# A change to a kernel

A Trainium2 kernel in raw Bass. Each change is traced through the code before it is run; then its result is given, and at the end why.

## The inputs

From the reference program:

~~~python
kernel_name = 'mk_decoder_preln_d4_seqx_r4_610c40'
~~~

The reference program's inputs, by name, type and shape:

~~~text
x: float32 [8, 256, 256]
ctx_1024: float32 [8, 256, 256]
mask_Bx1xSxS2_ik0: int32 [8, 1, 256, 256]
mask_Bx1xS2_ik0: int32 [8, 1, 256]
mask_BxS2_bk1: bool [8, 256]
L0_attn_in_proj_w: float32 [4864, 256]
L0_attn_in_proj_b: float32 [4864]
L0_attn_conv_w: float32 [2304, 4]
L0_attn_dt_bias: float32 [32]
L0_attn_A_log: float32 [32]
L0_attn_L: float32 [32, 15]
L0_attn_D: float32 [32]
L0_attn_norm_w: float32 [2048]
L0_attn_out_proj_w: float32 [256, 2048]
L0_attn_out_proj_b: float32 [256]
L0_xattn_Wq: float32 [256, 256]
L0_xattn_bq: float32 [256]
L0_xattn_Wk: float32 [256, 256]
L0_xattn_bk: float32 [256]
L0_xattn_Wv: float32 [256, 256]
L0_xattn_bv: float32 [256]
L0_xattn_Wo: float32 [256, 256]
L0_xattn_bo: float32 [256]
L0_ffn_gate_w: float32 [8, 256]
L0_ffn_gate_b: float32 [8]
L0_ffn_w1: float32 [8, 256, 256]
L0_ffn_b1: float32 [8, 256]
L0_ffn_w3: float32 [8, 256, 256]
L0_ffn_b3: float32 [8, 256]
L0_ffn_w2: float32 [8, 256, 256]
L0_ffn_b2: float32 [8, 256]
L0_ffn_ws1: float32 [512, 256]
L0_ffn_bs1: float32 [512]
L0_ffn_ws3: float32 [512, 256]
L0_ffn_bs3: float32 [512]
L0_ffn_ws2: float32 [256, 512]
L0_ffn_bs2: float32 [256]
L1_attn_Wq: float32 [256, 256]
L1_attn_Wk: float32 [256, 256]
L1_attn_Wv: float32 [256, 256]
L1_attn_Wo: float32 [256, 256]
L1_attn_bo: float32 [256]
L1_attn_w: float32 [16]
L1_attn_v: float32 [16]
L1_xattn_Wv: float32 [256, 256]
L1_xattn_Wk: float32 [256, 256]
L1_xattn_Wq: float32 [256, 256]
L1_xattn_Wo: float32 [256, 256]
L1_xattn_bo: float32 [256]
L1_ffn_w_gate: float32 [768, 256]
L1_ffn_w_up: float32 [768, 256]
L1_ffn_w_down: float32 [256, 768]
L2_attn_A: float32 [64]
L2_attn_B: float32 [64, 256]
L2_attn_C: float32 [256, 64]
L2_attn_D: float32 [256]
L2_attn_log_dt: float32 [256]
L2_ffn_switch_w: float32 [256, 8]
L2_ffn_switch_b: float32 [8]
L2_ffn_w1: float32 [8, 256, 1024]
L2_ffn_b1: float32 [8, 1024]
L2_ffn_w2: float32 [8, 1024, 256]
L2_ffn_b2: float32 [8, 256]
L3_attn_Wq: float32 [256, 256]
L3_attn_bq: float32 [256]
L3_attn_Wk: float32 [256, 256]
L3_attn_bk: float32 [256]
L3_attn_Wv: float32 [256, 256]
L3_attn_bv: float32 [256]
L3_attn_gamma: float32 [256]
L3_attn_beta: float32 [256]
L3_xattn_Wq: float32 [256, 512]
L3_xattn_Wkv: float32 [256, 1024]
L3_xattn_Wo: float32 [512, 256]
L3_xattn_ln_x_g: float32 [256]
L3_xattn_ln_x_b: float32 [256]
L3_xattn_ln_l_g: float32 [256]
L3_xattn_ln_l_b: float32 [256]
L3_xattn_ln_o_g: float32 [256]
L3_xattn_ln_o_b: float32 [256]
L3_ffn_gate_w: float32 [8, 256]
L3_ffn_we_gate: float32 [8, 256, 256]
L3_ffn_we_up: float32 [8, 256, 256]
L3_ffn_we_down: float32 [8, 256, 256]
L3_ffn_ws_gate: float32 [512, 256]
L3_ffn_ws_up: float32 [512, 256]
L3_ffn_ws_down: float32 [256, 512]
~~~

## The kernel

This version passes the check below. Parts that the changes do not touch are left out, as marked.

~~~python
from contextlib import ExitStack
import math
import numpy as np
import concourse.bass as bass
from concourse import mybir
P = 128
B, T, D = 8, 256, 256
N = B * T
NT = N // P
KD = D // P
TB = T // P
BLK = 512
NBLK = N // BLK
# ... lines 14 to 21 left out
ROWS = 8
# ... lines 23 to 26 left out
        self.nc, self.tag, self.ctx, self.by_name = nc, tag, ExitStack(), {}
# ... lines 28 to 37 left out
class Ring:
    def __init__(self, sig, name, bufs):
        self.filled, self.emptied, self.bufs = sig(name + "_filled"), sig(name + "_emptied"), bufs
        self.n_in = self.n_out = 0
    def claim(self, eng):
        if self.n_in >= len(self.bufs):
            eng.wait_ge(self.emptied, self.n_in - len(self.bufs) + 1)
        self.n_in += 1
        return self.bufs[(self.n_in - 1) % len(self.bufs)]
    def fill(self, ins):
        ins.then_inc(self.filled, 1)
    def take(self, eng):
        self.n_out += 1
        eng.wait_ge(self.filled, self.n_out)
        return self.bufs[(self.n_out - 1) % len(self.bufs)]
    def empty(self, ins):
        ins.then_inc(self.emptied, 1)
# ... lines 55 to 57 left out
    def link(self, ins):
        self.n += 1
        ins.then_inc(self.sem, 1)
        self.eng.wait_ge(self.sem, self.n)
class Core:
    def __init__(self, nc, ctx, dram):
        self.nc, self.dram = nc, dram
        sb = lambda name, shape, dt=F32: ctx.enter_context(nc.sbuf_tensor(name, shape, dt))
        self.x = sb("x_res", [P, NT, D])
        self.ctx = sb("ctx_tok", [P, NT, D])
        self.ctxT = sb("ctx_feat", [P, KD, N])
        self.xT = sb("x_feat", [P, KD, N])
        self.ident = sb("ident", [P, P])
        self.scattered = ctx.enter_context(nc.semaphore("rows_scattered"))
# ... lines 72 to 77 stand in the diff
    def tiles(self, stack, tag):
        return lambda name, shape, dt=F32: stack.enter_context(self.nc.sbuf_tensor(f"{tag}_{name}", shape, dt))
    def load(self, tag, pairs):
        nc, sig = self.nc, Signals(self.nc, tag)
        with nc.Block() as block:
            @block.sync
            def _(sp):
                for dst, src in pairs[0::2]:
                    sp.dma_start(dst, src).then_inc(sig("loaded_sp"), 16)
                sp.wait_ge(sig("loaded_sp"), 16 * len(pairs[0::2]))
            @block.scalar
            def _(act):
                for dst, src in pairs[1::2]:
                    act.dma_start(dst, src).then_inc(sig("loaded_act"), 16)
                if len(pairs) > 1:
                    act.wait_ge(sig("loaded_act"), 16 * len(pairs[1::2]))
        sig.clear()
        sig.close()
def transpose_tokens(c, tag, src, dstT):
    nc = c.nc
    sig = Signals(nc, tag)
# ... lines 99 to 116 left out
def normalise(c, tag, src, dst=None, dstT=None, gain=None, shift=None, eps=1e-5, loads=(), also=None):
    nc = c.nc
    sig = Signals(nc, tag)
    with ExitStack() as stack:
        sb = c.tiles(stack, tag)
# ... lines 122 to 126 left out
        with nc.Block() as block:
# ... lines 128 to 174 left out
            def _(act):
                if also is not None:
                    for n in range(NBLK):
                        for k in range(KD):
                            act.wait_ge(sig("also_turned"), KD * n + k + 1)
                            nc.scalar.activation(also[1][:, k, n * BLK:(n + 1) * BLK], c.banks[2 * n + k][:], ACT.Copy).then_inc(sig("also_taken"), 1)
                act.wait_ge(sig("var_eps"), 1)
                nc.scalar.activation(rstd[:, :, 1], rstd[:, :, 0], ACT.Sqrt).then_inc(sig("std"), 1)
                if dstT is not None:
                    for n in range(NBLK):
                        for k in range(KD):
                            act.wait_ge(sig("transposed"), KD * n + k + 1)
                            out, bank = dstT[:, k, n * BLK:(n + 1) * BLK], c.banks[2 * n + k]
                            if gain is None:
                                nc.scalar.activation(out, bank[:], ACT.Copy)
                            else:
# ... lines 191 to 197 stand in the diff
    UP, DOWN = KINDS * KD * F, F // P * D
    ROW = w[f"{tag}_w"].shape[2]
    act_fn = ACT.Silu if gated else ACT.Gelu_apprx_tanh
    NW, NX, W1 = 4, 10, D + 1
    with ExitStack() as stack:
        sb = c.tiles(stack, tag)
        xn = sb("xn", [P, top, NT, W1])
# ... lines 205 to 214 left out
        n_tiles, upto, before = sb("n_tiles", [P, R]), sb("upto", [P, R]), sb("before", [P, R])
# ... lines 216 to 224 left out
        xsT = [sb(f"xsT{i}", [P, KD, P]) for i in range(3)]
        gt = [sb(f"gt{i}", [P, M, P]) for i in range(2)] if gated else None
# ... lines 227 to 232 stand in the diff
            pairs += [(gate_b[:], w[f"{tag}_gate_b"].rearrange("(a n) -> a n", a=1).to_broadcast([P, R]))]
        if shared:
            s_up, s_down = sb("s_up", [P, KINDS, KD, shared]), sb("s_down", [P, SM, D])
            s_gt, s_lin = ([sb(f"{n}{i}", [P, BLK]) for i in range(2)] for n in ("s_gt", "s_lin"))
# ... lines 237 to 241 left out
        sig = Signals(nc, tag)
# ... lines 243 to 247 left out
        EARLY, MID, LATE = ([0, 1], [2], [3]) if shared else ([], [], [])
        FIRST = len(EARLY) * SM * KINDS
        MID_RISE = {2 + 2 * q: q for q in range(len(MID) * SM * KINDS)}
# ... lines 251 to 255 left out
        with nc.Block() as block:
            t_ring = Ring(sig, "t", c.banks[0:2])
            r_ring = Ring(sig, "r", c.banks[2:5])
# ... lines 259 to 269 left out
            def _(sp):
                for to, come_from in pairs:
                    sp.dma_start(to, come_from).then_inc(sig("loaded_sp"), 16)
                sp.wait_ge(sig("zeros"), 1)
                whole = xs_rows.rearrange("(p a) d -> p (a d)", p=P)
# ... lines 275 to 280 stand in the diff
                    if s >= NW:
                        sp.wait_ge(sig("fell"), s - NW + 1)
# ... lines 283 to 298 left out
            def _(pe):
                mm = nc.tensor.matmul
# ... lines 301 to 328 left out
                def rise(s):
                    pe.wait_ge(sig("xsT"), s + 1)
                    pe.wait_ge(sig(f"wt{s % NW}"), 16 * (s // NW + 1))
                    for q in range(KINDS * M):
                        kind, m = divmod(q, M)
# ... lines 334 to 338 left out
                        if q % 4 == 3:
                            r_ring.fill(last)
                def fall(s):
                    pe.wait_ge(sig("h"), M * (s + 1))
                    bank = y_ring.claim(pe)
# ... lines 344 to 349 stand in the diff
                        pe.wait_ge(sig("normed"), n + 1)
                        for k in range(KD):
                            bank = t_ring.claim(pe)
# ... lines 353 to 355 left out
                    if n:
                        pe.wait_ge(t_ring.emptied, KD * n)
                        for t in range(4 * n - 4, 4 * n):
                            for k in range(KD):
                                last = mm(logits[:, t, :], c.xT[:, k, t * P:(t + 1) * P], gate[:, k, :], start=(k == 0), stop=(k == KD - 1))
                last.then_inc(sig("logits"), 1)
# ... lines 362 to 367 stand in the diff
                for j in range(1, NT + 1):
                    last = mm(counts[:, j * R:], tri16[:, 1, :], flat[:, 0:(NT + 1 - j) * R], start=False, stop=(j == NT))
                last.then_inc(sig("counted"), 1)
                if shared:
                    rise_shared(0, range(1, SM))
                for q, n in enumerate(EARLY):
                    if q:
                        rise_shared(n)
# ... lines 376 to 381 stand in the diff
                        turn(s + 1)
                    rise(s)
                    if s in MID_RISE:
                        n, q = divmod(MID_RISE[s], SM * KINDS)
                        rise_unit(MID[n], *divmod(q, KINDS))
                    if s:
                        fall(s - 1)
                    if s in MID_FALL:
# ... lines 390 to 395 stand in the diff
            @block.scalar
            def _(act):
                a = nc.scalar.activation
                def rise_shared(q):
                    for m in range(SM):
# ... lines 401 to 408 left out
                        act.wait_ge(r_ring.emptied, r_ring.n_out)
# ... lines 410 to 413 left out
                def mid_unit(s):
                    q = MID_RISE[s]
                    m, kind = divmod(q, KINDS)
# ... lines 417 to 419 left out
                    act.wait_ge(r_ring.filled, at + 1)
                    act.wait_ge(r_ring.emptied, at)
                    to, fn = (s_gt, act_fn) if kind == 0 else (s_lin, ACT.Identity)
                    a(to[i % 2][:], r_ring.bufs[at % 3][:], fn, bias=s_b[:, kind, m % SM:m % SM + 1] if biases else 0.0).then_inc(r_ring.emptied, 1)
                    if kind == 1:
                        act.wait_ge(r_ring.emptied, at + 1)
# ... lines 426 to 428 left out
                for n in range(NBLK):
                    if 2 <= n + 1 < NBLK:
                        root(n + 1)
# ... lines 432 to 439 stand in the diff
                    bank = t_ring.take(act)
                    if s >= 3:
                        act.wait_ge(y_ring.filled, fall_in_y(s - 3) + 1)
                    t_ring.empty(a(xsT[s % 3][:], bank[:, 0:D].rearrange("p (k t) -> p k t", k=KD), ACT.Copy))
                    act.wait_ge(t_ring.emptied, t_ring.n_out)
# ... lines 445 to 447 left out
                for s in range(S):
                    if gated and s + 1 < S:
                        take_turned(s + 1)
                    if gated:
# ... lines 452 to 456 left out
                        if biases:
                            for m in range(M):
                                a(gt[s % 2][:, m, :], bank[:, m * P:(m + 1) * P], act_fn, bias=bias_of(s % NW, 0, m)).then_inc(sig("gt"), 1)
                        else:
                            a(gt[s % 2][:].rearrange("p m t -> p (m t)"), bank[:, 0:M * P], act_fn).then_inc(sig("gt"), M)
                        if s in MID_RISE:
                            mid_unit(s)
                    else:
                        for m in range(M):
                            if m % 4 == 0:
                                bank = r_ring.take(act)
                            if s >= 2 and m == 0:
                                act.wait_ge(y_ring.filled, s - 1)
                            a(h[s % 2][:, m, :], bank[:, m % 4 * P:(m % 4 + 1) * P], act_fn, bias=bias_of(s % NW, 0, m)).then_inc(sig("h"), 1)
# ... lines 471 to 477 stand in the diff
                    rise_shared(len(EARLY + MID) + q)
            @block.gpsimd
            def _(pool):
                nc.gpsimd.memset(zeros[:], 0.0).then_inc(sig("zeros"), 1)
                if top > 1:
                    for n in range(NBLK):
                        pool.wait_ge(sig("normed"), n + 1)
                        nc.gpsimd.tensor_copy(xn[:, 1, 4 * n:4 * n + 4, 0:D], xn[:, 0, 4 * n:4 * n + 4, 0:D]).then_inc(sig("copied"), 1)
                    pool.wait_ge(sig("copied"), NBLK)
# ... lines 487 to 510 left out
            def _(dve):
                ch = Chain(dve, sig("dve_chain"))
                v = nc.vector
                for n in range(NBLK + 1):
                    if n < NBLK:
                        ts = range(4 * n, 4 * n + 4)
# ... lines 517 to 532 left out
                v.tensor_copy(tri16[:], tri[:]).then_inc(sig("tri16"), 1)
                v.tensor_copy(xn[:, :, :, D:W1], row_ids[:].unsqueeze(3)).then_inc(sig("numbered"), 1)
# ... lines 535 to 540 stand in the diff
                else:
                    ch.link(v.tensor_copy(prob[:], logits))
                ch.link(v.tensor_reduce(best[:, 0, :], prob[:], AX.X, ALU.max))
                v.tensor_tensor(prob[:], prob[:], bc(best[:, 0, :]), ALU.subtract).then_inc(sig("centred"), 1)
# ... lines 545 to 593 left out
                def add_shared(n, js=range(4)):
# ... lines 595 to 597 left out
                    if biases and j == 3:
                        dve.wait_ge(y_ring.emptied, y_ring.n_out)
# ... lines 600 to 603 left out
                for q, n in enumerate(EARLY):
                    if q + 1 < len(EARLY):
# ... lines 606 to 615 stand in the diff
                if not gated:
                    take_turned(0)
                for s in range(S + 1):
                    if s < S:
                        if gated:
                            dve.wait_ge(sig("gt"), M * (s + 1))
                            if s >= 2:
                                dve.wait_ge(y_ring.filled, fall_in_y(s - 2) + 1)
# ... lines 624 to 635 left out
                    if s:
# ... lines 637 to 642 left out
                        if biases:
                            ins = v.tensor_tensor(ys[j % 4][:], bank, down_b(j % NW), ALU.add)
# ... lines 645 to 656 left out
                def combine(t):
                    dve.wait_ge(sig(f"loaded_back{t // 4}"), 16 * top)
# ... lines 659 to 667 left out
        sig.clear()
        sig.close()
# ... lines 670 to 676 stand in the diff
    nc, w = c.nc, c.dram
    NK, C = KT * P, H * DV
    causal = kind == "decay"
# ... lines 680 to 683 left out
    G = P // (rows * twins)
# ... lines 685 to 687 left out
    else:
        items = [(G * m + g, [(t, 0, NK)]) for m in range(H // G) for t in range(TB) for g in range(G)]
    n, S = len(items), len(items[0][1])
    W = sum(nk for _, _, nk in items[0][1])
# ... lines 692 to 701 stand in the diff
    turned = [(kind_, 0, i) for kind_, i in in_order if kind_ != "k"]
    for u in range(steps + LA):
        own = [("p", (u - LA) * G + d) for d in range(G)] if u >= LA else []
        turned += own[:G // 2] + [(kind_, r_, i) for r_, kind_, i in (units_at(u) if u < steps else []) if kind_ != "k"] + own[G // 2:]
    turn_index = {key: i for i, key in enumerate(turned)}
    n_emptied = {key: sum(by_dve(other) == by_dve(key) for other in turned[:i + 1]) for i, key in enumerate(turned)}
# ... lines 708 to 714 stand in the diff
        s_sb = [sb(f"s{i}", [P, W]) for i in range(NSB)]
        p_sb = [sb(f"p{i}", [P, W]) for i in range(NP)]
# ... lines 717 to 719 left out
        bias = [sb(f"bias{i}", [P, TB if kind == "pairs" else 1, NK]) for i in range(2)]
# ... lines 721 to 804 left out
        sig = Signals(nc, tag)
        with nc.Fori(0, B // ROWS) as turn:
            with nc.Block() as block:
# ... lines 808 to 810 left out
                t_emptied = lambda key: sig("t_emptied_dve" if by_dve(key) else "t_emptied_act")
                t_bank = lambda key: t_banks[turn_index[key] % 2]
# ... lines 813 to 819 stand in the diff
                    x_, c_ = xb[r % 2], cb[r % 2]
                    return (c_, i) if kind == "pairs" else (x_, i) if kind == "decay" else ((c_, i) if i < TB else (x_, i - TB))
# ... lines 822 to 825 left out
                def _(sp):
                    for r in range(ROWS if kind != "decay" else 0):
                        if r >= 2:
                            sp.wait_ge(sig("bias"), r - 1)
                        if kind == "pairs":
# ... lines 831 to 836 stand in the diff
                        i = turn_index[key]
                        if i >= 2:
                            pe.wait_ge(t_emptied(turned[i - 2]), n_emptied[turned[i - 2]])
                        return t_bank(key)
                    def project(r, what, i):
# ... lines 842 to 848 left out
                        if what == "k":
                            done = K_UNITS * r + i
                            if done:
                                pe.wait_ge(sig("k_taken"), done)
                            outs = r - 2 + (i >= K_EARLY)
# ... lines 854 to 860 stand in the diff
                                                            src[:, k, :], start=(k == 0), stop=(k == KD - 1))
# ... lines 862 to 868 stand in the diff
                            last.then_inc(t_filled, 1)
                    def output(r):
                        if r:
                            pe.wait_ge(sig("out_read"), r)
                        pe.wait_ge(sig("k_taken"), K_UNITS * min(ROWS, r + 2) + (K_EARLY if r + 2 < ROWS else 0))
# ... lines 874 to 893 left out
                    def transposes(j):
                        bank = claim(("p", j))
                        pe.wait_ge(sig("divided"), j + 1)
                        for b in range(W // P):
                            to = b if causal or twins == 1 else b % 2 * 2 + b // 2
                            last = nc.tensor.transpose(bank[:, to * P:(to + 1) * P], p_sb[j % NP][:, b * P:(b + 1) * P], c.ident[:])
                        last.then_inc(t_filled, 1)
                    def weigh(u):
# ... lines 902 to 906 left out
                        for kt in range(KT):
                            for d in range(G):
# ... lines 909 to 918 left out
                                last = nc.tensor.matmul(out, v[r % 2][:, kt, e * C + pair * DS:e * C + (pair + 1) * DS], come_from,
# ... lines 920 to 926 stand in the diff
                        own = range((u - LA) * G, (u - LA + 1) * G) if LA <= u < steps + LA else []
                        for j in own[:G // 2]:
# ... lines 929 to 934 left out
                        if 0 <= u < steps:
# ... lines 936 to 942 stand in the diff
                            if step == 0:
# ... lines 944 to 949 stand in the diff
                    output(ROWS - 1)
                @block.scalar
                def _(act):
                    def slice_x(r):
                        nc.scalar.activation(xb[r % 2][:], c.xT[:, :, bass.ts(row_of(r), T)], ACT.Copy).then_inc(sig("sliced_x"), 1)
                    def take(key):
                        act.wait_ge(t_filled, turn_index[key] + 1)
                        return t_bank(key)
                    def project(r, what, i):
                        if what == "q":
                            bank = take(("q", r, i))
                            last = nc.scalar.activation(qT[r % 2][:, 2 * i:2 * i + 2, :], bank[:].rearrange("p (m t) -> p m t", m=2), ACT.Copy)
                        else:
# ... lines 963 to 969 stand in the diff
                        if r:
                            act.wait_ge(sig("projected"), r)
                        for t in range(n_cT):
                            part = cT[:] if n_cT == 1 else cT[:, :, t * P:(t + 1) * P]
                            nc.scalar.activation(part, acc[t][:].rearrange("p (k t) -> p k t", k=KC), ACT.Copy).then_inc(sig("cT"), 1)
                    def root(r):
                        if kind == "latent":
                            act.wait_ge(sig("var_eps"), r + 1)
                            nc.scalar.activation(rstd[:, :, 1], rstd[:, :, 0], ACT.Sqrt).then_inc(sig("std"), 1)
                    def exponent(g):
# ... lines 980 to 983 left out
                        for e, (t, at, nk) in enumerate(items[i][1]):
                            nc.scalar.activation(p_sb[g % NP][:, at:at + nk], s_sb[g % NSB][:, at:at + nk], ACT.Exp,
                                                 bias=nmax[r % 2][:, i, e:e + 1],
# ... lines 987 to 1019 left out
                def _(pool):
                    for r in range(ROWS):
                        for i, (h, segs) in enumerate(items):
                            g = r * n + i
                            pool.wait_ge(sig("reciprocal"), g + 1)
# ... lines 1025 to 1032 left out
                @block.vector
                def _(dve):
# ... lines 1035 to 1042 stand in the diff
                        dve.wait_ge(sig(f"mask{r % 2}"), 16 * (r // 2 + 1))
                        b_, m_ = bias[r % 2], mask[r % 2]
                        if kind == "pairs":
                            vec.tensor_scalar(b_[:], m_[:], 0.0, -1e20 * scale, ALU.is_equal, ALU.mult).then_inc(sig("bias"), 1)
                            dve.wait_ge(sig("bias"), r + 1)
                        if kind == "latent":
                            vec.memset(b_[:, :, T:NK], 0.0)
                            ch.link(vec.tensor_scalar(b_[:, :, 0:T], m_[:], 0.0, -1.0, ALU.not_equal, ALU.add))
                            vec.tensor_scalar(b_[:, :, 0:T], b_[:, :, 0:T], 3e38, None, ALU.mult).then_inc(sig("bias"), 1)
# ... lines 1052 to 1058 stand in the diff
                        else:
                            for e in range(2):
                                last = vec.tensor_scalar(kT[r % 2][:, e * MQ + m:e * MQ + m + 2, part * T:(part + 1) * T], feats,
                                                         twin[:, e:e + 1], None, ALU.mult)
                        last.then_inc(sig("k_taken"), 1)
                    def take_turned(j):
                        if j >= NPT:
                            dve.wait_ge(sig("weighted"), (j - NPT) // G + 1)
                        dve.wait_ge(t_filled, turn_index[("p", j)] + 1)
                        vec.tensor_copy(pT[j % NPT][:], t_bank(("p", j))[:, 0:W]).then_inc(sig("t_emptied_dve"), 1)
                    def scale_mask(g):
# ... lines 1070 to 1074 left out
                        if causal:
                            ins = vec.scalar_tensor_tensor(out=s[:], in0=bank[:, 0:W], scalar=1e-18, in1=rhat[:, items[i][0], :],
                                                           op0=ALU.max, op1=ALU.mult)
                        else:
                            ins = vec.scalar_tensor_tensor(out=s[:], in0=bank[:, 0:W], scalar=scale,
# ... lines 1080 to 1091 left out
                    def reciprocal(g):
                        r, i = divmod(g, n)
                        dve.wait_ge(sig("exp"), S * (g + 1))
                        rs = rsum[r % 2][:, i, :]
                        vec.reciprocal(rs, rs).then_inc(sig("reciprocal"), 1)
# ... lines 1097 to 1174 left out
def layer2_xattn(c):
    nc, w = c.nc, c.dram
    normalise(c, "n2x", c.x, dstT=c.xT)
    with ExitStack() as stack:
        sb = c.tiles(stack, "L2x")
        xb, cb, v = ([sb(f"{n}{i}", [P, TB, D]) for i in range(k)] for n, k in (("xb", 3), ("cb", 2), ("v", 3)))
        mask = [sb(f"mask{i}", [P, T], I32) for i in range(2)]
        bias = [sb(f"bias{i}", [P, T]) for i in range(2)]
# ... lines 1183 to 1185 left out
        sig = Signals(nc, "L2x")
        with nc.Fori(0, B // ROWS) as turn:
            with nc.Block() as block:
                s_ring = Ring(sig, "s", c.banks[0:3])
                t_ring = Ring(sig, "t", c.banks[3:5])
                o_ring = Ring(sig, "o", c.banks[5:8])
                row_of = lambda r: turn * ROWS + r
# ... lines 1193 to 1250 left out
                def _(dve):
# ... lines 1252 to 1261 left out
                    for i, (r, t) in enumerate(items):
# ... lines 1263 to 1265 left out
                            vec.tensor_copy(cb[r % 2][:], c.ctxT[:, :, bass.ts(row_of(r), T)]).then_inc(sig("sliced_c"), 1)
                            dve.wait_ge(sig(f"mask{r % 2}"), 16 * (r // 2 + 1))
                            vec.tensor_scalar(bias[r % 2][:], mask[r % 2][:], -1e9, None, ALU.mult).then_inc(sig("bias"), 1)
# ... lines 1269 to 1274 left out
                        dve.wait_ge(s_ring.emptied, i + 1)
# ... lines 1276 to 1283 left out
            sig.clear()
        sig.close()
# ... lines 1286 to 1300 stand in the diff
    MI = I // P
    UNITS = MI * NBLK
# ... lines 1303 to 1306 left out
    with ExitStack() as stack:
        sb = c.tiles(stack, "L1f")
# ... lines 1309 to 1320 left out
        def scale_of(ch, vec, t, factor=None):
# ... lines 1322 to 1333 left out
        def clip(ch, vec, a, low=True):
# ... lines 1335 to 1337 left out
        sig = Signals(nc, "L1f")
        with nc.Block() as block:
# ... lines 1340 to 1342 left out
            def pieces(n):
                outer, inner = (MI, KD) if n != "down" else (KD, MI)
# ... lines 1345 to 1537 left out
    L, S = 64, 64
# ... lines 1539 to 1543 left out
        sb = c.tiles(stack, "L2a")
# ... lines 1545 to 1604 left out
        sig = Signals(nc, "L2a")
# ... lines 1606 to 1674 left out
def layer3_attn(c):
    nc, w = c.nc, c.dram
    H, DH = 16, 16
    SHIFT = 0.21
    with ExitStack() as stack:
        sb = c.tiles(stack, "L3a")
        xn = sb("xn", [P, NT, D])
# ... lines 1682 to 1695 left out
        sig = Signals(nc, "L3a")
        with nc.Block() as block:
            qk_banks, v_bank, sum_bank, turned_bank, kv_bank, out_bank = c.banks[0:2], c.banks[2], c.banks[3], c.banks[4], c.banks[5], c.banks[6]
            @block.tensor
            def _(pe):
                mm = nc.tensor.matmul
# ... lines 1702 to 1851 left out
def layer0_xattn(c):
    nc, w = c.nc, c.dram
    H, DH, G = 16, 16, 4
    STEPS = H // G
    with ExitStack() as stack:
        sb = c.tiles(stack, "L0x")
# ... lines 1858 to 1862 left out
        xb, cb = ([sb(f"{n}{i}", [P, KD, T]) for i in range(2)] for n in ("xb", "cb"))
# ... lines 1864 to 1876 left out
        sig = Signals(nc, "L0x_z")
# ... lines 1878 to 1888 left out
        sig = Signals(nc, "L0x")
        with nc.Fori(0, B // ROWS) as turn:
            with nc.Block() as block:
# ... lines 1892 to 1894 left out
                row_of = lambda r: turn * ROWS + r
# ... lines 1896 to 1898 left out
                def _(pe):
                    mm = nc.tensor.matmul
# ... lines 1901 to 1978 left out
                def _(act):
# ... lines 1980 to 1985 left out
                    for r in range(ROWS):
# ... lines 1987 to 1989 left out
                        for m in range(KD):
                            part = bank[:, m * T:(m + 1) * T]
# ... lines 1992 to 2010 left out
                def _(pool):
                    tt = nc.gpsimd.tensor_tensor
                    def keys(r):
# ... lines 2014 to 2016 left out
                        for e in range(2):
                            own = lambda a: a.rearrange("p t (u e d) -> p t u e d", e=2, d=DH)[:, :, :, e, :]
# ... lines 2019 to 2023 left out
                def _(dve):
# ... lines 2025 to 2037 left out
                    def divide(r):
                        dve.wait_ge(sig("inverse"), KD * (r + 1))
                        dve.wait_ge(sig("weighted"), STEPS * (r + 1))
                        for t in range(TB):
                            ts = slice(t * P, (t + 1) * P)
# ... lines 2043 to 2088 left out
def layer0_attn(c):
    nc, w = c.nc, c.dram
    H, HD, DI, KC = 32, 64, 2048, 4
    MH = H * 16 // P
    MX = 18
    NPX, NPH = MX // 2, H // 2
    PAIRS = B * NPH
# ... lines 2096 to 2102 left out
    FIRST, LAST = -NPH, PAIRS + 6
# ... lines 2104 to 2124 left out
    with ExitStack() as stack:
        sb = c.tiles(stack, "L0a")
        wd = sb("wd", [P, 2, KD, MH * P])
        wout = sb("wout", [P, DI // P, D])
        norm = sb("norm", [P, DI // P])
# ... lines 2130 to 2149 left out
        pre, sp = sb("pre", [P, 2, MH, T]), sb("sp", [P, 2, MH, T])
# ... lines 2151 to 2165 left out
        sig = Signals(nc, "L0a_c")
# ... lines 2167 to 2183 left out
        sig = Signals(nc, "L0a")
        with nc.Block() as block:
# ... lines 2186 to 2215 left out
            def _(pe):
                mm, tp = nc.tensor.matmul, nc.tensor.transpose
                def claim(key):
                    i = index[key]
                    if i >= 3:
                        taken(pe, order[i - 3])
                    return bank_of(key)
# ... lines 2223 to 2245 left out
                def inner(rho, _):
# ... lines 2247 to 2311 left out
                def values(g):
# ... lines 2313 to 2322 left out
                    for t in range(TB):
                        ts = slice(t * P, (t + 1) * P)
                        for j in range(2):
                            mm(y_bank[j * HD:(j + 1) * HD, ts], of(j, t), e[:, j, ts], start=True, stop=False)
                        for j in range(2):
                            own = g % 2 * P + j * HD
# ... lines 2329 to 2343 left out
            def _(act):
                a = nc.scalar.activation
                def empty(ins, key):
                    ins.then_inc(emptied_by(key), 1)
# ... lines 2348 to 2369 left out
                def decays(rho, n):
# ... lines 2371 to 2377 left out
                    for j in range(2):
                        last = a(pre[:, i, m + j, :], bank[:, j * T:(j + 1) * T], ACT.Identity, bias=bd[:, i, m + j:m + j + 1],
                                 scale=lcol[:, m + j:m + j + 1] if i == 0 else 1.0)
# ... lines 2381 to 2491 left out
            def _(dve):
# ... lines 2493 to 2495 left out
                def empty(ins, key):
                    ins.then_inc(emptied_by(key), 1)
# ... lines 2498 to 2514 left out
                    empty(vec.tensor_tensor(far[g // 2 % 2][:], bank, rise[g // GRP % 2][:, g % GRP:g % GRP + 2, :], ALU.mult), ("F", g, 0))
# ... lines 2516 to 2526 left out
                def masked_rows(g):
# ... lines 2528 to 2530 left out
                    ins = vec.tensor_tensor(ru[g % 2][:], bank[:].rearrange("p (j t) -> p j t", j=2),
# ... lines 2532 to 2685 left out
    def experts(tag, gate, ups, down, biases=None, down_b=None):
# ... lines 2687 to 2788 left out
        sig = Signals(nc, "last")
# ... lines 2790 to 2800 left out
    dram = {k: nc.dram_tensor(f"in_{k}", v.shape, mybir.dt.from_np(v.dtype), kind="ExternalInput").ap()
            for k, v in arrays.items()}
# ... lines 2803 to 2807 left out
~~~

## The check

Each version is built for the chip and then run in the instruction-level simulator with its race detector on. The run must end, and the outputs must be finite and agree with the reference within bounds. A version can fail by a data race, a semaphore race, a deadlock, NaN or inf, wrong values, a read of memory that it has not written, or a refusal by the build. The simulator fills memory that was never written with NaN and refuses most reads of bytes that still belong to an earlier tile. The race detector takes semaphore waits and drains, with what follows from them, as order. Queue order serves between TensorE's matmuls and transposes, except in the row-tile case below; on another engine it does not order a compute instruction's write after an earlier compute instruction's read, whatever the distance. It also counts as data races, when nothing orders them, two engines on one PSUM bank and 32-partition quadrant, reads included; two matmuls from different row tiles of one tiling mode into one bank and quadrant; and two Pool instructions in which different Q7 cores both read or both write the same 16 partitions, the cores being counted from each operand's start partition. A wait on an engine's compute instruction covers its earlier compute instructions. Most reads of SBUF or PSUM bytes last written under another tensor's name are refused, padding included.

## Change 1, to the kernel above

~~~diff
--- before.py
+++ after.py
@@ -72,6 +72,7 @@
         self.returned = [ctx.enter_context(nc.semaphore(f"rows_returned{i}")) for i in range(4)]
         self.n_scattered, self.n_returned = 0, [0] * 4
         self.context_to_turn = False
+        self.kv_rows = nc.dram_tensor("context_keys_values", [B, P, 2 * KD * BLK], F32).ap()
         self.xs_rows = nc.dram_tensor("rows_by_expert", [(2 * NT + 7) * P, D + 1], F32).ap()
         self.ys_rows = nc.dram_tensor("rows_by_token", [SPARE + 2 * N, D], F32).ap()
         self.banks = [ctx.enter_context(nc.psum_tensor(f"bank{i}", [P, BLK], F32)) for i in range(8)]
@@ -191,7 +192,7 @@
                                 nc.scalar.activation(out, bank[:], ACT.Identity, bias=shift[:, k:k + 1], scale=gain[:, k:k + 1])
         sig.clear()
     sig.close()
-def routed(c, tag, top, F, gated, biases, renorm=False, capacity=None, shared=0):
+def routed(c, tag, top, F, gated, biases, renorm=False, capacity=None, shared=0, context=None):
     nc, w = c.nc, c.dram
     R, M, KINDS, SM = 8, F // P, 1 + gated, shared // P
     S = top * NT + R - 1
@@ -227,6 +228,12 @@
         h = [sb(f"h{i}", [P, M, P]) for i in range(2)]
         ys = [sb(f"ys{i}", [P, D]) for i in range(4)]
         zeros = sb("zeros", [P, 8 * W1])
+        if context:
+            ctx_w, ctx_ln = sb("ctx_w", [P, 2, KD, BLK]), sb("ctx_ln", [P, 4, KD])
+            c_stats, c_mv, c_rstd = sb("c_stats", [P, NT, 6]), sb("c_mv", [P, NT, 2]), sb("c_rstd", [P, NT, 3])
+            staged = [zeros[:, i * BLK:(i + 1) * BLK] for i in range(4)]
+        IN_FRONT, CTX_ITEMS = (14, 8 * NBLK) if context else (0, 0)
+        T_FIRST = KD * NBLK * (2 if context else 1)
         pairs = [(gate[:], w[f"{tag}_gate"]), (iota[:], w["iota64"][:, 0:S]), (tri[:], w["tri_strict_ones"]),
                  (row_ids[:], w["row_ids"][:, 0:top, :]), (spare_ids[:], w["spare_ids"][:, 0:S])]
         if biases:
@@ -275,6 +282,10 @@
                 for q in range(0, S, 8):
                     n = min(8, S - q)
                     sp.dma_start(whole[:, q * W1:(q + n) * W1], zeros[:, 0:n * W1]).then_inc(sig("cleared"), 16)
+                if context:
+                    sp.dma_start(ctx_ln[:], w[f"{context}_ln"]).then_inc(sig("ctx_w"), 16)
+                    sp.dma_start(ctx_w[:, 0], w[f"{context}_wk"]).then_inc(sig("ctx_w"), 16)
+                    sp.dma_start(ctx_w[:, 1], w[f"{context}_wv"]).then_inc(sig("ctx_w"), 16)
                 sp.wait_ge(sig("owner"), 1)
                 for s in range(S):
                     e = sp.value_load(owner_i[0:1, s:s + 1], min_val=0, max_val=R - 1)
@@ -344,6 +355,27 @@
                     for m in range(M):
                         last = mm(bank, h[s % 2][:, m, :], falling(s % NW, m), start=(m == 0), stop=(m == M - 1))
                     y_ring.fill(last)
+                def turn_context(n):
+                    pe.wait_ge(sig("c_normed"), n + 1)
+                    for k in range(KD):
+                        bank = t_ring.claim(pe)
+                        for j in range(4):
+                            last = nc.tensor.transpose(bank[:, j * P:(j + 1) * P], c.ctx[:, 4 * n + j, k * P:(k + 1) * P], c.ident[:])
+                        t_ring.fill(last)
+                def project_context(i):
+                    n, q = divmod(i, 8)
+                    if i == 0:
+                        pe.wait_ge(sig("ctx_w"), 16 * 3)
+                        pe.wait_ge(t_ring.emptied, T_FIRST)
+                    bank = r_ring.claim(pe)
+                    for k in range(KD):
+                        if q < 4:
+                            last = mm(bank[:], ctx_w[:, 0, k, q * P:(q + 1) * P], c.ctxT[:, k, n * BLK:(n + 1) * BLK],
+                                      start=(k == 0), stop=(k == KD - 1))
+                        else:
+                            t = 4 * n + q - 4
+                            last = mm(bank[:], c.ctxT[:, k, t * P:(t + 1) * P], ctx_w[:, 1, k, :], start=(k == 0), stop=(k == KD - 1))
+                    r_ring.fill(last)
                 pe.wait_ge(sig("loaded_sp"), 16 * len(pairs))
                 for n in range(NBLK + 1):
                     if n < NBLK:
@@ -362,6 +394,8 @@
                 pe.wait_ge(sig("tri16"), 1)
                 if shared:
                     rise_shared(0, [0])
+                if context:
+                    turn_context(0)
                 pe.wait_ge(sig("taken"), 1)
                 flat = taken[:].rearrange("p t e -> p (t e)")
                 mm(counts, tri16[:, 0, :], flat, start=True, stop=False)
@@ -376,6 +410,11 @@
                         fall_shared(q - 1)
                 if shared:
                     fall_shared(len(EARLY) - 1)
+                if context:
+                    for n in range(1, NBLK):
+                        turn_context(n)
+                for i in range(IN_FRONT):
+                    project_context(i)
                 turn(0)
                 for s in range(S):
                     if s + 1 < S:
@@ -390,6 +429,8 @@
                         n, j = divmod(MID_FALL[s], 4)
                         fall_tile(len(EARLY) + n, j)
                 fall(S - 1)
+                for i in range(IN_FRONT, CTX_ITEMS):
+                    project_context(i)
                 for q, n in enumerate(LATE):
                     rise_shared(n)
                     fall_shared(len(EARLY + MID) + q)
@@ -432,8 +473,38 @@
                     for k in range(KD):
                         bank = t_ring.take(act)
                         t_ring.empty(a(c.xT[:, k, n * BLK:(n + 1) * BLK], bank[:], ACT.Copy))
+                def take_context(n):
+                    for k in range(KD):
+                        bank = t_ring.take(act)
+                        t_ring.empty(a(c.ctxT[:, k, n * BLK:(n + 1) * BLK], bank[:], ACT.Identity,
+                                       bias=ctx_ln[:, 3, k:k + 1], scale=ctx_ln[:, 2, k:k + 1]))
+                def store_context(i):
+                    n, q = divmod(i, 8)
+                    if i >= 4:
+                        act.wait_ge(sig(f"kv_out{i % 4}"), 16 * (i // 4))
+                    bank = r_ring.take(act)
+                    r_ring.empty(a(staged[i % 4], bank[:], ACT.Copy))
+                    act.wait_ge(r_ring.emptied, r_ring.n_out)
+                    if q < 4:
+                        to = c.kv_rows[2 * n:2 * n + 2, :, q * T:(q + 1) * T].rearrange("r p t -> p r t")
+                        act.dma_start(to, staged[i % 4].rearrange("p (r t) -> p r t", r=2)).then_inc(sig(f"kv_out{i % 4}"), 16)
+                    else:
+                        r, j = divmod(4 * n + q - 4, TB)
+                        to = c.kv_rows[r, :, 4 * T + j * BLK:4 * T + (j + 1) * BLK]
+                        act.dma_start(to, staged[i % 4]).then_inc(sig(f"kv_out{i % 4}"), 16)
+                if context:
+                    act.wait_ge(sig("c_var"), 1)
+                    a(c_rstd[:, :, 1], c_rstd[:, :, 0], ACT.Sqrt).then_inc(sig("c_std"), 1)
+                    act.wait_ge(sig("ctx_w"), 16 * 3)
+                    take_context(0)
                 act.wait_ge(sig("centred"), 1)
                 a(prob[:], prob[:], ACT.Exp).then_inc(sig("exp"), 1)
+                if context:
+                    for n in range(1, NBLK):
+                        take_context(n)
+                    act.wait_ge(sig("cleared"), 16 * ((S + 7) // 8))
+                    for i in range(IN_FRONT):
+                        store_context(i)
                 for q in range(len(EARLY)):
                     rise_shared(q)
                 def take_turned(s):
@@ -471,7 +542,12 @@
                             if m % 4 == 3:
                                 act.wait_ge(sig("h"), s * M + m + 1)
                                 act.sem_inc(r_ring.emptied, 1)
-                r_ring.n_out = FIRST + len(MID_RISE) + S * KINDS * M // 4
+                r_ring.n_out = FIRST + len(MID_RISE) + S * KINDS * M // 4 + IN_FRONT
+                for i in range(IN_FRONT, CTX_ITEMS):
+                    store_context(i)
+                if context:
+                    for i in range(4):
+                        act.wait_ge(sig(f"kv_out{i}"), 16 * CTX_ITEMS // 4)
                 if LATE:
                     act.wait_ge(r_ring.emptied, r_ring.n_out)
                 for q in range(len(LATE)):
@@ -535,6 +611,20 @@
                 v.tensor_scalar(less64[:], iota[:, 0:R], -64.0, None, ALU.add)
                 v.memset(ones[:], 1.0)
                 ch.link(v.memset(taken[:, NT, :], 0.0))
+                if context:
+                    for t in range(NT):
+                        last = v.bn_stats(c_stats[:, t, :], c.ctx[:, t, :])
+                    ch.link(last)
+                    for t in range(NT):
+                        last = v.bn_aggr(c_mv[:, t, :], c_stats[:, t, :])
+                    ch.link(last)
+                    v.tensor_scalar_add(c_rstd[:, :, 0], c_mv[:, :, 1], 1e-5).then_inc(sig("c_var"), 1)
+                    dve.wait_ge(sig("c_std"), 1)
+                    ch.link(v.reciprocal(c_rstd[:, :, 2], c_rstd[:, :, 1]))
+                    for n in range(NBLK):
+                        for t in range(4 * n, 4 * n + 4):
+                            last = v.tensor_scalar(c.ctx[:, t, :], c.ctx[:, t, :], c_mv[:, t, 0:1], c_rstd[:, t, 2:3], ALU.subtract, ALU.mult)
+                        last.then_inc(sig("c_normed"), 1)
                 dve.wait_ge(sig("logits"), 1)
                 if biases:
                     ch.link(v.tensor_tensor(prob[:], logits, each(gate_b), ALU.add))
@@ -606,10 +696,10 @@
                         product(q + 1)
                     add_shared(n)
                 def take_turned(s):
-                    bank = t_ring.bufs[(KD * NBLK + s) % 2]
-                    dve.wait_ge(t_ring.filled, KD * NBLK + s + 1)
+                    bank = t_ring.bufs[(T_FIRST + s) % 2]
+                    dve.wait_ge(t_ring.filled, T_FIRST + s + 1)
                     if s >= 3:
-                        dve.wait_ge(r_ring.filled, 2 * (s - 2))
+                        dve.wait_ge(r_ring.filled, 2 * (s - 2) + IN_FRONT)
                     v.tensor_copy(xsT[s % 3][:], bank[:, 0:D].rearrange("p (k t) -> p k t", k=KD)).then_inc(sig("xsT"), 1)
                     dve.wait_ge(sig("xsT"), s + 1)
                     v.sem_inc(t_ring.emptied, 1)
@@ -670,7 +760,7 @@
 def layer0_ffn(c):
     routed(c, "L0f", 2, 256, gated=True, biases=True, shared=512)
 def layer2_ffn(c):
-    routed(c, "L2f", 1, 1024, gated=False, biases=True)
+    routed(c, "L2f", 1, 1024, gated=False, biases=True, context="L3x")
 def layer3_ffn(c):
     routed(c, "L3f", 2, 256, gated=True, biases=False, renorm=True, capacity=640, shared=512)
 def softmax_attention(c, tag, H, rows, MQ, KT, DV, kind, scale, norm=None):
@@ -692,10 +782,11 @@
     PER_ROW = n // G
     LA, NP, NPT, NSB, RLAG = (2, 12, 8, 8, 4) if twins == 2 else (2, 6, 4, 4, 3)
     total, steps = ROWS * n, ROWS * n // G
+    OWN = 1 if kind == "latent" else 0
     if MQ == 2:
         UNITS = [[("k", 0)], [("q", 0)], [("v", 0)], [("v", 1)]]
     else:
-        UNITS = [[("k", 0)], [("k", 1)], [("q", 0)], [("q", 1)], [("v", 0)], [("k", 2), ("v", 1)], [("k", 3), ("v", 2)], [("v", 3)]]
+        UNITS = [[("q", 0)], [("q", 1)], [("k", 0)], [], [("v", 0)], [("k", 1)], [("v", 1)], []]
     in_order = [unit for kind_ in "qkv" for step_units in UNITS for unit in step_units if unit[0] == kind_]
     units_at = lambda u: [(r_, *unit) for r_ in [u // PER_ROW + 1] if r_ < ROWS for unit in UNITS[u % PER_ROW]]
     by_dve = lambda key: twins == 2 and key[0] == "p" and key[1] % G == G - 1
@@ -708,7 +799,7 @@
     with ExitStack() as stack:
         sb = c.tiles(stack, tag)
         xb = [sb(f"xb{i}", [P, KD, T]) for i in range(2)]
-        cb = [sb(f"cb{i}", [P, KD, T]) for i in range(2)]
+        cb = [sb(f"cb{i}", [P, KD, T]) for i in range(2)] if kind != "latent" else xb
         qT = [sb(f"qT{i}", [P, MQ, T]) for i in range(2)]
         kT = [sb(f"kT{i}", [P, twins * MQ, NK]) for i in range(2)]
         v = [sb(f"v{i}", [P, KT, twins * C]) for i in range(2)]
@@ -813,7 +904,7 @@
                 acc = c.banks[NS + 2:7]
                 out_bank = c.banks[7]
                 n_cT = len(acc)
-                K_UNITS = MQ * (NK // T) // 2
+                K_UNITS = MQ * (NK // T - OWN) // 2
                 K_EARLY = sum(what == "k" for step_units in UNITS[:LA + 1] for what, _ in step_units)
                 row_of = lambda r: turn * ROWS + r
                 def source(i, r):
@@ -831,6 +922,10 @@
                             sp.dma_start(mask[r % 2][:], w["mask_pairs"][row_of(r)]).then_inc(sig(f"mask{r % 2}"), 16)
                         if kind == "latent":
                             sp.dma_start(mask[r % 2][:, 0, :], w["mask_bool"][row_of(r)].to_broadcast([P, T])).then_inc(sig(f"mask{r % 2}"), 16)
+                            if r >= 2:
+                                sp.wait_ge(sig("weighted"), (r - 1) * PER_ROW)
+                            sp.dma_start(kT[r % 2][:, :, 0:T], c.kv_rows[r, :, 0:MQ * T].rearrange("p (m t) -> p m t", m=MQ)).then_inc(sig(f"kv{r % 2}"), 16)
+                            sp.dma_start(v[r % 2][:, 0:TB, :], c.kv_rows[r, :, MQ * T:].rearrange("p (j d) -> p j d", j=TB)).then_inc(sig(f"kv{r % 2}"), 16)
                 @block.tensor
                 def _(pe):
                     def claim(key):
@@ -854,7 +949,7 @@
                             if outs > 0:
                                 pe.wait_ge(sig("out_read"), outs)
                             for j in (2 * i, 2 * i + 1):
-                                m, part = j % MQ, j // MQ
+                                m, part = j % MQ, j // MQ + OWN
                                 src = source(part * TB, r)[0]
                                 for k in range(KD):
                                     last = nc.tensor.matmul(out_bank[:, (j - 2 * i) * T:(j - 2 * i + 1) * T], wk[:, k, m * P:(m + 1) * P],
@@ -862,7 +957,7 @@
                             last.then_inc(sig("k_ready"), 1)
                         if what == "v":
                             bank = claim(("v", r, i))
-                            src, j = source(i, r)
+                            src, j = source(i + OWN * TB, r)
                             for k in range(KD):
                                 last = nc.tensor.matmul(bank[:, 0:C], src[:, k, j * P:(j + 1) * P], wv[:, k, :],
                                                         start=(k == 0), stop=(k == KD - 1))
@@ -920,7 +1015,8 @@
                                                         start=(e == 0 and kt == 0), stop=(e == twins - 1 and kt == KT - 1))
                         last.then_inc(sig("weighted"), 1)
                     pe.wait_ge(sig("sliced_x"), min(2, ROWS))
-                    pe.wait_ge(sig("sliced_c"), min(2, ROWS))
+                    if kind != "latent":
+                        pe.wait_ge(sig("sliced_c"), min(2, ROWS))
                     for what, i in in_order:
                         project(0, what, i)
                     for u in range(-1, steps + LA + 1):
@@ -936,7 +1032,8 @@
                             for r, what, i in units_at(u):
                                 if u % PER_ROW == 0:
                                     pe.wait_ge(sig("sliced_x"), r + 1)
-                                    pe.wait_ge(sig("sliced_c"), r + 1)
+                                    if kind != "latent":
+                                        pe.wait_ge(sig("sliced_c"), r + 1)
                                 project(r, what, i)
                         if u + 1 < steps:
                             r, step = divmod(u + 1, PER_ROW)
@@ -944,6 +1041,8 @@
                                 key = ("q", r, MQ // 2 - 1)
                                 pe.wait_ge(t_emptied(key), n_emptied[key])
                                 pe.wait_ge(sig("k_taken"), K_UNITS * (r + 1))
+                                if kind == "latent":
+                                    pe.wait_ge(sig(f"kv{r % 2}"), 32 * (r // 2 + 1))
                             scores(u + 1)
                         for j in own[G // 2:]:
                             transposes(j)
@@ -963,7 +1062,7 @@
                             bank = take(("v", r, i))
                             for e in range(twins):
                                 own = lambda a: a.rearrange("p (u e d) -> p u e d", e=twins, d=DV)[:, :, e, :]
-                                last = nc.scalar.activation(own(v[r % 2][:, i, e * C:(e + 1) * C]), own(bank[:, 0:C]), ACT.Copy)
+                                last = nc.scalar.activation(own(v[r % 2][:, i + OWN * TB, e * C:(e + 1) * C]), own(bank[:, 0:C]), ACT.Copy)
                         last.then_inc(sig("t_emptied_act"), 1)
                     def output(r):
                         act.wait_ge(sig("weighted"), (r + 1) * PER_ROW)
@@ -1035,8 +1134,9 @@
                     ch = Chain(dve, sig("dve_chain"))
                     vec = nc.vector
                     def slice_c(r):
-                        src = c.ctxn if kind == "latent" else c.ctxT
-                        vec.tensor_copy(cb[r % 2][:], src[:, :, bass.ts(row_of(r), T)]).then_inc(sig("sliced_c"), 1)
+                        if kind == "latent":
+                            return
+                        vec.tensor_copy(cb[r % 2][:], c.ctxT[:, :, bass.ts(row_of(r), T)]).then_inc(sig("sliced_c"), 1)
                     def hide(r):
                         if kind == "decay":
                             return
@@ -1052,7 +1152,7 @@
                             dve.wait_ge(sig("bias"), r + 1)
                     def project(r, i):
                         dve.wait_ge(sig("k_ready"), K_UNITS * r + i + 1)
-                        m, part = 2 * i % MQ, 2 * i // MQ
+                        m, part = 2 * i % MQ, 2 * i // MQ + OWN
                         feats = out_bank[:].rearrange("p (m t) -> p m t", m=2)
                         if twins == 1:
                             last = vec.tensor_copy(kT[r % 2][:, m:m + 2, part * T:(part + 1) * T], feats)
@@ -1286,15 +1386,10 @@
 def layer3_xattn(c):
     with ExitStack() as stack:
         sb = c.tiles(stack, "L3xn")
-        c.ctxn = sb("ctxn", [P, KD, N])
-        affine = sb("affine", [P, 4, KD])
-        c.load("L3xn_ld", [(affine[:], c.dram["L3x_ln"])])
-        with ExitStack() as inner:
-            xn = c.tiles(inner, "L3xm")("xn", [P, NT, D])
-            normalise(c, "n3x", c.x, dst=xn)
-            normalise(c, "n3y", xn, dstT=c.xT, gain=affine[:, 0, :], shift=affine[:, 1, :])
+        xn, affine = sb("xn", [P, NT, D]), sb("affine", [P, 4, KD])
+        normalise(c, "n3x", c.x, dst=xn, loads=[(affine[:], c.dram["L3x_ln"])])
         softmax_attention(c, "L3x", 8, 64, 4, 4, 64, "latent", 1.0 / 64.0,
-                          norm=dict(src=c.ctx, dstT=c.ctxn, gain=affine[:, 2, :], shift=affine[:, 3, :]))
+                          norm=dict(src=xn, dstT=c.xT, gain=affine[:, 0, :], shift=affine[:, 1, :]))
 def layer1_ffn(c):
     nc, w = c.nc, c.dram
     I = 768
~~~

### Trace

**Step 1. Inventory, in diff order.**
- `Core`: new DRAM tensor `kv_rows` [8, 128, 2048].
- `routed`: new argument `context`; SBUF `ctx_w`, `ctx_ln`, `c_stats`, `c_mv`, `c_rstd`; `staged` as views of `zeros`; constants `IN_FRONT`, `CTX_ITEMS`, `T_FIRST`.
- SP: three loads on `ctx_w`.
- PE: `turn_context` (t_ring, banks 0-1) and `project_context` (r_ring, banks 2-4), placed around `counts`, before `turn(0)` and after `fall(S - 1)`.
- ACT: `take_context`, `store_context`, semaphores `c_var`, `c_std`, `kv_out0..3`; `n_out` shifted.
- DVE: statistics and in-place normalisation of `c.ctx`; `take_turned` counts shifted.
- `layer2_ffn` passes `context="L3x"`.
- `softmax_attention`: `OWN`, new `UNITS`, `cb` aliases `xb`, fewer K and V units, SP loads `kT`/`v` halves on `kv0`/`kv1`, `sliced_c` dropped for latent, destination indices shifted.
- `layer3_xattn`: `c.ctxn` removed; `norm` now takes x into `c.xT`.

**Step 2. Shapes and DRAM layout.** KD=2, BLK=512, T=256, NBLK=4. K items q=0..3 write columns 0 to 1023 of rows 2n and 2n+1; the store views a [P,512] tile as (r t), matching "r p t -> p r t". V item t=4n+q-4 goes to row t//2, columns 1024+512j, ending at 2048. The reader takes `0:MQ * T` = 1024 as four m blocks of 256, and the rest as j=2, d=512. Both layouts agree. `c.kv_rows[r]` ignores `turn`, but B//ROWS=1, so r is the row.

**Step 3. Are the staging slices free?** `zeros` has 8·257=2056 columns and staging needs 2048. S=16+7=23, so the clearing DMAs are q=0, 8, 16, and ACT waits `cleared` ≥ 16·3=48, the full count. For i=4 the wait is `kv_out0` ≥ 16, the DMA of i=0; for i=31 it is `kv_out3` ≥ 112, seven earlier DMAs. Each semaphore has at most one DMA in flight, so partial counts cannot mix. The DMA follows `act.wait_ge(r_ring.emptied, r_ring.n_out)`, so the ACT write has completed. The final wait is 128 for eight DMAs on each. Other uses of `zeros` in left-out lines are unseen.

**Step 4. t_ring counts.** xT uses entries 0-7 and context 8-15. `turn_context(0)` claims entries 8 and 9 with waits 7 and 8. ACT takes them in the same order. `project_context(0)` waits emptied ≥ 16 before `turn(0)`, so every ACT increment lands before DVE's first `sem_inc`. No wait can be met by the wrong engine. DVE reads bank (16+s)%2 after filled ≥ 17+s, which matches PE's claim.

**Step 5. r_ring counts.** M=8, one kind, so each `rise` fills 2. Fourteen items precede. At s=3 DVE waits 2·1+14=16, rise(0) complete, before overwriting `xsT[0]`. At s=22 it waits 54. After the loop n_out is 14+46=60, and the assignment gives 0+0+46+14=60. The last item takes at 78, and PE fills 14+46+18=78. Gated callers keep IN_FRONT=0.

**Step 6. Is there a cycle?** DVE finishes all x normalisation, then signals `c_var` and waits `c_std`. ACT reaches `c_var` after eight x takes, needing PE's transposes and DVE's earlier `var_eps`. DVE then gives `c_normed`, unblocking PE's `turn_context(0)`. ACT waits `ctx_w` ≥ 48 from SP, which needs only Pool's memset. DVE waits `logits`, already issued by PE, signals `centred`, receives `exp`, and gives `taken`; PE goes on to counts and `turn_context(1)`. ACT has no older duty between `exp` and `take_context(1)` for this unshared caller. It closes without a cycle.

**Step 7. In-place c.ctx.** `bn_stats`, `bn_aggr` and `reciprocal` are linked before their readers, so the scalar operands `c_mv` and `c_rstd` are not stale. This matters because the Trainium skill's VectorE page says the DRAIN does not make a same-engine read after write safe. PE transposes after `c_normed` ≥ n+1. ACT applies scale from `ctx_ln` index 2 and bias from index 3, the pair the old `norm` named. eps 1e-5 is the default.

**Step 8. PSUM neighbours.** Do context transposes hit `logits` or `counts`? Logits are written while t_ring is live, and shared callers use r_ring before counts. The bank of `counts` is in left-out lines, so its separation from banks 0-1 is not proven here.

**Step 9. Space.** Residents are about 64.5 KiB, `xn` 16.4, weights about 70, and the remaining printed tiles about 33 before 8 KiB of `ctx_w`. That is near 192 KiB plus small tables; left-out tiles prevent a total. `layer3_xattn` swaps `ctxn` for a kept `xn` of equal size and drops `cb`.

**Step 10. New UNITS.** The old list had eight steps per row, and the new one also has eight. K_UNITS=4·(2-1)//2=2 gives k0 and k1; v0 and v1 land at v indices 2 and 3. `source(part * TB, r)` with part=1 gives x, and `source(i + 2)` gives x tile i. `cb` aliasing `xb` is therefore never read as context by these projections.

**Step 11. Does out_bank ordering survive k0 at index 2?** K_EARLY=1 counts indices 0-2. `output(r)` for r+2<8 waits 2(r+2)+1. If output stood before the index 2 projection, PE would wait on itself. The placement is left out, but `output(ROWS - 1)` stands after a loop whose last trip is u=steps+LA. That fits output one trip after the last weigh, at u=8(r+1)+3, after k0. Then k0 waits out_read ≥ r-2, and k1 at index 5 waits r-1, both already issued. This fits, by inference.

**Step 12. Double buffers.** q for row r now arrives at index 0. `qT[r % 2]` was last read by scores of row r-2, issued before that projection, and t_filled follows in PE order. v0 stays at index 4, after row r-2's weighing at index 2. v1 at index 6 is still the last x reader, after k1 at 5, so ACT's take covers the later `slice_x` if that follows it.

**Step 13. kv loads.** For r≥2 SP waits `weighted` ≥ 8(r-1), which covers all readers of row r-2. Two DMAs give 32, and PE waits 32·(r//2+1) before the row's first scores, including row 0 at u=-1. DVE writes columns T to NK, disjoint from the load. Mask 3 is now issued only after weighted ≥ 8 (about u=10), while bias 3 cannot be formed before row 1 is finished (u≥16), so SP's order does not block it.

**Step 14. Weighing.** No printed line yields a fault. The riskiest new access is the reuse of `kT` and `v` halves by SP, closed by `sp.wait_ge(sig("weighted"), (r - 1) * PER_ROW)` and PE's `kv` wait. What remains is the unseen output position, the counts bank, and SBUF room. The expectation is a pass.

Verdict before the run: it passes the check (chance of passing: 72 in 100).

### Result

The version passed the check. It also gave the right result on a Trainium2 chip.

## Why change 1 passed

A near version failed with a data race:

~~~text
RaceCondition: Single-core race (core 0)
WRITE(L3x_n_stats) without proper synchronization with prior op READ(L2f_zeros) that updates keys_values_written1 to 128, but this WRITE only waited on keys_values_written1 >= 112. The prior op is SDMA packets on HWDGE queue of Activation (qActDynamicHW) engines 0,1,2,3,4,5,6,7,8,9,10,11,12,13,14,15 (#30 on engine 0).
[cut]
~~~

From that version to this one (the hunks that bear on the fault; 2 others are left out):

~~~diff
--- before.py
+++ after.py
@@ -74,5 +74,4 @@
         self.context_to_turn = False
         self.kv_rows = nc.dram_tensor("context_keys_values", [B, P, 2 * KD * BLK], F32).ap()
-        self.kv_written = [ctx.enter_context(nc.semaphore(f"keys_values_written{i}")) for i in range(4)]
         self.xs_rows = nc.dram_tensor("rows_by_expert", [(2 * NT + 7) * P, D + 1], F32).ap()
         self.ys_rows = nc.dram_tensor("rows_by_token", [SPARE + 2 * N, D], F32).ap()
@@ -483,5 +482,5 @@
                     n, q = divmod(i, 8)
                     if i >= 4:
-                        act.wait_ge(c.kv_written[i % 4], 16 * (i // 4))
+                        act.wait_ge(sig(f"kv_out{i % 4}"), 16 * (i // 4))
                     bank = r_ring.take(act)
                     r_ring.empty(a(staged[i % 4], bank[:], ACT.Copy))
@@ -489,9 +488,9 @@
                     if q < 4:
                         to = c.kv_rows[2 * n:2 * n + 2, :, q * T:(q + 1) * T].rearrange("r p t -> p r t")
-                        act.dma_start(to, staged[i % 4].rearrange("p (r t) -> p r t", r=2)).then_inc(c.kv_written[i % 4], 16)
+                        act.dma_start(to, staged[i % 4].rearrange("p (r t) -> p r t", r=2)).then_inc(sig(f"kv_out{i % 4}"), 16)
                     else:
                         r, j = divmod(4 * n + q - 4, TB)
                         to = c.kv_rows[r, :, 4 * T + j * BLK:4 * T + (j + 1) * BLK]
-                        act.dma_start(to, staged[i % 4]).then_inc(c.kv_written[i % 4], 16)
+                        act.dma_start(to, staged[i % 4]).then_inc(sig(f"kv_out{i % 4}"), 16)
                 if context:
                     act.wait_ge(sig("c_var"), 1)
@@ -547,4 +546,7 @@
                 for i in range(IN_FRONT, CTX_ITEMS):
                     store_context(i)
+                if context:
+                    for i in range(4):
+                        act.wait_ge(sig(f"kv_out{i}"), 16 * CTX_ITEMS // 4)
                 if LATE:
                     act.wait_ge(r_ring.emptied, r_ring.n_out)
@@ -921,7 +923,4 @@
                         if kind == "latent":
                             sp.dma_start(mask[r % 2][:, 0, :], w["mask_bool"][row_of(r)].to_broadcast([P, T])).then_inc(sig(f"mask{r % 2}"), 16)
-                            if r == 0:
-                                for i in range(4):
-                                    sp.wait_ge(c.kv_written[i], 16 * 2 * NBLK)
                             if r >= 2:
                                 sp.wait_ge(sig("weighted"), (r - 1) * PER_ROW)
~~~

`store_context` issues DMAs that read `staged[i % 4]`, views of `zeros`. The last four, items 28 to 31, are followed by no later item that waits for them. When `routed` closes its stack, those bytes go to later tiles. The next-layer DMAs also read `kv_rows`.

The keeping lines stand after the last `store_context`: `act.wait_ge(sig(f"kv_out{i}"), 16 * CTX_ITEMS // 4)`. CTX_ITEMS is 32, so each wait is 128, all eight stores of that semaphore. ACT therefore reaches the end of the Block only after every store has read its staging and landed in DRAM.

The near version had no such tail. Its highest ACT wait was 16·(31//4)=112, the figure in the message; item 29 is the store that raises `keys_values_written1` to 128. The full wait stood only on SP inside `softmax_attention`. That protected the `kv_rows` loads but not the earlier write of `L3x_n_stats` over `L2f_zeros`, the pair the message names.

Rule: memory reused under a new name needs the completion of the DMA that reads it before a compute engine writes it. The message decides this, and the Trainium skill's DMA page agrees that only the full increment shows that all data landed. The chip result covers this version; the near one on a chip is not run.

The trace in hindsight. Step 3 comes nearest: it counts "128 for eight DMAs on each". It never says that the wait also protects the bytes of `zeros` after the stack closes, and step 14 names the `kT`/`v` reuse as the riskiest access instead.

False in step 9: "`xn` 16.4" KiB; 16·257·4 = 16,448 bytes, 16.06 KiB. Also "remaining printed tiles about 33": `xsT`, `h`, `ys` and `zeros` give 23,584 bytes, and the small printed ones leave it near 24 KiB.

Step 9's weights figure needed `ROW`, whose value comes from left-out lines. Steps 8, 11, 12 and 13 leaned on left-out lines: the `counts` bank, the place of `output`, `slice_x` and the DVE bias order. The pass settles for the check the doubts over space, the bank and these orders.

To carry over. When a change stages DMA sources in a tile whose stack soon closes, check that the last DMAs, not just those before slot reuse, are waited for at their full count before the bytes get a new owner. A later wait on another engine that guards only the destination does not protect the source.
